# A change to a kernel

A Trainium2 kernel in raw Bass. Each change is traced through the code before it is run; then its result is given, and at the end why.

## The inputs

From the reference program:

~~~python
kernel_name = 'mk_adj_resnorm_d2_adj_r2_5b0937'
~~~

The reference program's inputs, by name, type and shape:

~~~text
x: float32 [16, 512, 128]
adj: float32 [512, 512]
L0_gnn_W1: float32 [256, 128]
L0_gnn_b1: float32 [256]
L0_gnn_g1: float32 [256]
L0_gnn_be1: float32 [256]
L0_gnn_W2: float32 [128, 256]
L0_gnn_b2: float32 [128]
L0_gnn_g2: float32 [128]
L0_gnn_be2: float32 [128]
L1_gnn_alpha_train: float32 [512]
L1_gnn_w: float32 [128, 128]
L1_gnn_d: float32 [128]
L1_gnn_fc_in_w: float32 [128, 128]
L1_gnn_fc_in_b: float32 [128]
~~~

## The kernel

This version passes the check below. Parts that the changes do not touch are left out, as marked.

~~~python
from contextlib import ExitStack
from math import comb
import concourse.bass as bass
from concourse import mybir
F32 = mybir.dt.float32
F32R = mybir.dt.float32r
ALU = mybir.AluOpType
ACT = mybir.ActivationFunctionType
AX = mybir.AxisListType
P = 128
EPS = 1e-5
STEPS = 8
DT = 1.0 / STEPS
def gnn_kernel(nc, x, adj, W1, b1, g1, be1, W2, b2, g2, be2, alpha, w, d, fin_w, fin_b, out):
    B, N, D = x.shape
    H = W1.shape[0]
    T = N // P
    FH = H // P
    GB = 4
    NG = B // GB
# ... lines 21 to 24 left out
    with ExitStack() as ctx:
# ... lines 26 to 34 left out
        zT = at("zT", 0, [P, FH, B, N])
        oT = zT[:, 0]
# ... lines 37 to 40 left out
        diag_t = at("diag_t", 56, [P, T, P])
        A_sum = at("A_sum", 54, [P, N])
        junk = at("junk", 44, [P, T, N])
        UT_hi = at("UT_hi", 32, [P, 2, 3, N], F32R)
        UT_lo = at("UT_lo", 44, [P, 2, 3, N], F32R)
        x1_hi = at("x1_hi", 56, [P, 2, N], F32R)
        x1_lo = at("x1_lo", 60, [P, 2, N], F32R)
        PT_hi = at("PT_hi", 64, [P, T, N], F32R)
        PT_lo = at("PT_lo", 72, [P, T, N], F32R)
        P2_hi = at("P2_hi", 80, [P, T, N], F32R)
        P2_lo = at("P2_lo", 88, [P, T, N], F32R)
        Ah_hi = at("Ah_hi", 96, [P, T, N], F32R)
        Ah_lo = at("Ah_lo", 104, [P, T, N], F32R)
        P3_hi = at("P3_hi", 96, [P, T, N], F32R)
        P3_lo = at("P3_lo", 104, [P, T, N], F32R)
        Pn_hi = at("Pn_hi", 112, [P, T, T, P], F32R)
        Pn_lo = at("Pn_lo", 120, [P, T, T, P], F32R)
        Z2_hi = at("Z2_hi", 112, [P, T, GB, D], F32R)
        Z2_lo = at("Z2_lo", 120, [P, T, GB, D], F32R)
        X_hi = at("X_hi", 128, [P, 2, N], F32R)
# ... lines 61 to 63 left out
        A_n = at("A_n", 144, [P, T, N])
        h_hi = at("h_hi", 128, [P, 2, FH, 2, N], F32R)
        h_lo = at("h_lo", 144, [P, 2, FH, 2, N], F32R)
        V_hi = at("V_hi", 128, [P, T, GB * D], F32R)
        V_lo = at("V_lo", 136, [P, T, GB * D], F32R)
        Z01 = at("Z01", 144, [P, T, GB, 2, D])
        Pn_32 = at("Pn_32", 152, [P, T, T, P])
        X = at("X", 160, [P, 4, N])
# ... lines 72 to 75 left out
        Z2 = at("Z2", 201, [P, T, D])
        V_32 = at("V_32", 168, [P, 2, GB * D])
        y_out = at("y_out", 172, [P, T, GB, D])
        G_hi = at("G_hi", 181.5, [P, 3, 3, D], F32R)
        G_lo = at("G_lo", 186, [P, 3, 3, D], F32R)
        ZB = at("ZB", 190.5, [P, T, 3 * D])
# ... lines 82 to 86 left out
        ident = at("ident", 200.5, [P, P])
# ... lines 88 to 93 left out
        vecT = at("vecT", 204, [P, 16])
        st1 = at("st1", 204.25, [P, FH, B, 6])
        st2 = at("st2", 205, [P, B, 6])
        c_row = at("c_row", 201, [P, N])
        ones_c = at("ones_c", 205.5, [P, 2])
# ... lines 99 to 101 left out
        c_hl = at("c_hl", 206.5, [P, T, 2], F32R)
# ... lines 103 to 105 left out
        B1, G1, BE1, B2, G2, BE2, DV, FB = 0, 2, 4, 6, 7, 8, 9, 10
# ... lines 107 to 111 left out
        mvx, sdx, rsx, nmx = small2[:, 0:8], small2[:, 8:12], small2[:, 12:16], small2[:, 16:20]
        c2, ms, sq_warm = small2[:, 20:24], small2[:, 24:28], small2[:, 28:29]
        mvy, sdy, rsy, nmy = ([small3[:, 20 * i + a:20 * i + z] for i in range(2)]
                              for a, z in ((0, 8), (8, 12), (12, 16), (16, 20)))
        wide = [ctx.enter_context(nc.psum_tensor(f"banks{2 * i}", [P, 2, 512], F32)) for i in range(4)]
        bank = [wide[i // 2][:, i % 2] for i in range(8)]
        def sem(name):
            return ctx.enter_context(nc.semaphore(name))
        adj_in, vec_in, w_in, w12_in, f_in, alpha_in = (sem(n) for n in (
            "adj_in", "vec_in", "w_in", "w12_in", "f_in", "alpha_in"))
        x_in = [sem(f"x_in{i}") for i in range(4)]
        out_sent = [sem(f"out_sent{t}") for t in range(T)]
        id_zero, id_ready, consts_ready = sem("id_zero"), sem("id_ready"), sem("consts_ready")
        vec_tr, w_tr, w12_tr, vec_ready, wT_ready, W_hi_ready, W_ready = (sem(n) for n in (
# ... lines 126 to 131 stand in the diff
        R_mm, R_ready = sem("R_mm"), sem("R_ready")
        X_hi_ready, X_split, agg_done, ag_hi_ready, agg_split = (sem(n) for n in (
            "X_hi_ready", "X_split", "agg_done", "ag_hi_ready", "agg_split"))
        z_done, z_stored, bn_link, bn_sq, bn_sd = (sem(n) for n in ("z_done", "z_stored", "bn_link", "bn_sq", "bn_sd"))
        bn1_ready, bn2_ready = sem("bn1_ready"), sem("bn2_ready")
        h_ready, h_hi_ready, h_hi_act, h_split, o_done, o_stored = (sem(n) for n in (
            "h_ready", "h_hi_ready", "h_hi_act", "h_split", "o_done", "o_stored"))
        PT_tr, PT_hi_ready, PT_ready = sem("PT_tr"), sem("PT_hi_ready"), sem("PT_ready")
        P2_mm, P2_hi_ready, P2_ready = sem("P2_mm"), sem("P2_hi_ready"), sem("P2_ready")
        P3_mm, P3_hi_ready, P3_ready = sem("P3_mm"), sem("P3_hi_ready"), sem("P3_ready")
        F_mm, F_evac = sem("F_mm"), sem("F_evac")
        G_hi_ready, G_ready = sem("G_hi_ready"), sem("G_ready")
        c_link, c2_mm, c2_row, c2_ready = sem("c_link"), sem("c2_mm"), sem("c2_row"), sem("c2_ready")
        zb_link, ZB_ready = sem("zb_link"), sem("ZB_ready")
# ... lines 146 to 154 stand in the diff
        HEAD = 4
# ... lines 156 to 161 stand in the diff
        def _(sp):
            sp.dma_start(al_in, alpha.rearrange("(p t) -> p t", t=T)).then_inc(alpha_in, 16)
            sp.dma_start(A_n[:], adj_v).then_inc(adj_in, 16)
# ... lines 165 to 177 left out
            with sp.Fori(1, B // 4) as i:
                for s in range(4):
                    sp.wait_ge(X_split, i * 4 + (s - 3))
                    sp.dma_start(X[:, s], x_v[i * 4 + s]).then_inc(x_in[s], 16)
# ... lines 182 to 197 stand in the diff
        def _(pool):
            pool.memset(ident[:], 0.0).then_inc(id_zero, 1)
            pool.memset(vec[:], 0.0).then_inc(id_zero, 1)
            pool.wait_ge(id_zero, 2)
            pool.affine_select(out=ident[:], in_=ident[:], compare_op=ALU.not_equal, fill=1.0, base=0,
                               pattern=[[-1, P]], channel_multiplier=1).then_inc(id_ready, 1)
            pool.memset(ones_c[:], 1.0)
# ... lines 205 to 210 stand in the diff
                                          c_n[:, t:t + 1], 1.0, ALU.mult, ALU.mult)
            last.then_inc(pool_link, 1)
            link += 1
# ... lines 214 to 258 left out
        def _(act):
            act.wait_ge(alpha_in, 16)
            act.activation(al, al_in, ACT.Sigmoid).then_inc(al_ready, 1)
            act.wait_ge(consts_ready, 1)
            act.activation(sq_warm, eps_t, ACT.Sqrt)
            act.wait_ge(adj_in, 16)
# ... lines 265 to 279 stand in the diff
            act.wait_ge(w12_tr, 1)
            act.activation(W1_hi[:], bank[5][:, 0:H], ACT.Copy)
            act.activation(W2_hi[:].rearrange("p f d -> p (f d)"), bank[5][:, H:2 * H], ACT.Copy).then_inc(W_hi_ready, 1)
            act.sem_inc(z_stored, 4)
            act.wait_ge(vec_ready, 1)
            def extra(key):
# ... lines 286 to 288 left out
                act.wait_ge(F_mm, j + 1)
                for m in range(3 * (j % 3), 3 * (j % 3) + 3):
                    k = STEPS - m
# ... lines 292 to 305 stand in the diff
                                   bias=vecT[:, B1 + f:B1 + f + 1]).then_inc(z_stored, 1)
                if head:
                    extra((b, "h"))
# ... lines 309 to 320 left out
            act.activation(v1e, mv1.rearrange("p (f two) -> p f two", two=2)[:, :, 1], ACT.Sqrt,
                           bias=eps_t).then_inc(bn_sd, 1)
            def relu(j, s):
                for f in (1, 0):
                    z = zT[:, f, bass.ds(j * 2, 2), :]
# ... lines 326 to 356 stand in the diff
            def affine(c, s):
                act.activation(y_T[:, s % 2], oT[:, c, :], ACT.Identity, bias=t2, scale=s2).then_inc(y_ready, 1)
            def root(c):
                act.wait_ge(x_mom, c + 1)
                act.activation(sdx, mvx.rearrange("p (t two) -> p t two", two=2)[:, :, 1], ACT.Sqrt,
                               bias=eps_t).then_inc(x_sd, 1)
            def normalize(c, s):
                act.wait_ge(x_norm, c + 1)
                for t in range(T):
                    part = X[:, s % 4, t * D:(t + 1) * D]
                    last = act.activation(part, part, ACT.Identity, bias=nmx[:, t:t + 1], scale=rsx[:, t:t + 1])
                last.then_inc(x1_ready, 1)
            def x1_high(c, s):
# ... lines 370 to 379 stand in the diff
                    root(c + 1)
                u_high(c, s, 1)
# ... lines 382 to 392 stand in the diff
                    act.activation(V_hi[:, t], V_32[:, t % 2], ACT.Copy).then_inc(V_hi_ready, 1)
            def out_root(g, t):
                act.wait_ge(y_mom, g * T + (t + 1))
                act.activation(sdy[t % 2], mvy[t % 2].rearrange("p (t two) -> p t two", two=2)[:, :, 1], ACT.Sqrt,
                               bias=eps_t).then_inc(y_sd, 1)
            def out_normalize(g, t):
                act.wait_ge(y_norm, g * T + (t + 1))
                for s in range(GB):
                    part = y_out[:, t, s]
# ... lines 402 to 418 stand in the diff
            stage_u(1, 1)
            with act.Fori(0, NG - 1) as g:
                for s in range(GB):
                    stage_z(g * GB + s, s)
                    stage_u(g * GB + (s + 2), s + 2)
# ... lines 424 to 454 stand in the diff
            dve.reciprocal(dinv, sd).then_inc(dinv_ready, 1)
            dve.wait_ge(dinv_ready, 1)
            for t in (0, 2):
                dve.tensor_scalar(A2[:, t], A_n[:, t].rearrange("p (q u) -> p u q", u=T), dinv[:, t:t + 1],
# ... lines 459 to 469 left out
            dve.wait_ge(wT_ready, 1)
            dve.tensor_scalar(wTd[:], wT[:], d_cl, None, ALU.mult).then_inc(wT_ready, 1)
# ... lines 472 to 477 stand in the diff
                                                in1=c_d[:, t:t + 1], op0=ALU.mult, op1=ALU.add)
            last.then_inc(c_link, 1)
            dve.wait_ge(c_link, 1)
            dve.tensor_copy(c_hl[:, :, 0], c1).then_inc(c_link, 1)
# ... lines 482 to 489 left out
            dve.tensor_tensor(W1_lo[:], bank[5][:, 0:H], W1_hi[:].bitcast(F32), ALU.subtract).then_inc(W_ready, 1)
            dve.tensor_tensor(W2_lo[:].rearrange("p f d -> p (f d)"), bank[5][:, H:2 * H],
                              W2_hi[:].rearrange("p f d -> p (f d)").bitcast(F32), ALU.subtract).then_inc(W_ready, 1)
            dve.wait_ge(R_mm, 1)
# ... lines 494 to 500 stand in the diff
                if kind == "R":
                    a, z, n = powers[j]
# ... lines 503 to 518 stand in the diff
                if not more:
                    last.then_inc(bn_link, 1)
                if head:
                    extra((b, "h"))
            for s in range(HEAD):
                layer1(s, s, head=True)
# ... lines 525 to 536 stand in the diff
                last = dve.bn_aggr(mv1[:, 2 * f:2 * f + 2], st1[:, f].rearrange("p b k -> p (b k)"))
            last.then_inc(bn_sq, 1)
            pt_low(T - 1)
# ... lines 540 to 544 left out
            dve.tensor_tensor(ms[:, 0:FH], mv1.rearrange("p (f two) -> p f two", two=2)[:, :, 0], s1,
                              ALU.mult).then_inc(bn_link, 1)
            dve.wait_ge(bn_link, 5)
            dve.tensor_tensor(t1, vecT[:, BE1:BE1 + FH], ms[:, 0:FH], ALU.subtract).then_inc(bn1_ready, 1)
# ... lines 549 to 590 stand in the diff
            dve.reciprocal(rstd2, v2e).then_inc(bn_link, 1)
            dve.wait_ge(bn_link, 7)
            dve.tensor_tensor(s2, rstd2, vecT[:, G2:G2 + 1], ALU.mult).then_inc(bn_link, 1)
            dve.wait_ge(bn_link, 8)
            dve.tensor_tensor(ms[:, 2:3], mv2[:, 0:1], s2, ALU.mult).then_inc(bn_link, 1)
            dve.wait_ge(bn_link, 9)
# ... lines 597 to 603 stand in the diff
            def moments(c, s, x_wait):
                dve.wait_ge(x_in[s % 4], x_wait)
                dve.wait_ge(y_tr, c + 1)
                dve.tensor_tensor(X[:, s % 4], X[:, s % 4], bank[0], ALU.add).then_inc(r_ready, 1)
# ... lines 608 to 616 left out
            def norm_scale(c):
                dve.wait_ge(x_sd, c + 1)
                dve.reciprocal(rsx, sdx).then_inc(x_rstd, 1)
                dve.wait_ge(x_rstd, c + 1)
                dve.scalar_tensor_tensor(out=nmx, in0=mvx.rearrange("p (t two) -> p t two", two=2)[:, :, 0],
                                         scalar=-1.0, in1=rsx, op0=ALU.mult, op1=ALU.mult).then_inc(x_norm, 1)
            def x1_low(c, s):
                dve.wait_ge(x1_hi_ready, c + 1)
# ... lines 625 to 659 stand in the diff
                dve.tensor_tensor(V_lo[:, t], V_32[:, t % 2], V_hi[:, t].bitcast(F32),
                                  ALU.subtract).then_inc(V_split, 1)
            def stage_v(g):
                for t in range(T):
                    if t >= 2:
                        dve.wait_ge(V_split, g * T + (t - 1))
                    dve.wait_ge(V_done, g * T + (t + 1))
                    dve.tensor_tensor(V_32[:, t % 2].rearrange("p (s d) -> p s d", d=D),
                                      bank[6 + t % 2].rearrange("p (s d) -> p s d", d=D), Z01[:, t, :, 1],
                                      ALU.add).then_inc(V_sum, 1)
                    if t:
                        v_low(g, t - 1)
                v_low(g, T - 1)
            def out_scale(g, t):
                dve.wait_ge(y_sd, g * T + (t + 1))
                dve.reciprocal(rsy[t % 2], sdy[t % 2]).then_inc(y_rstd, 1)
# ... lines 676 to 682 stand in the diff
                    dve.tensor_tensor(y_out[:, t], bank[6 + t % 2].rearrange("p (s d) -> p s d", d=D),
                                      Z01[:, t, :, 0], ALU.add).then_inc(q_ready, 1)
                    dve.wait_ge(q_ready, g * T + (t + 2))
                    for s in range(GB):
                        last = dve.bn_stats(st_y[:, s], y_out[:, t, s])
                    last.then_inc(ys_link, 1)
                    dve.wait_ge(ys_link, g * T + (t + 1))
                    dve.nop(nofuse=True)
# ... lines 691 to 705 stand in the diff
            with dve.Fori(0, NG - 1) as g:
                for s in range(GB):
                    stage_z(g * GB + s, s, (s > 0, s > 0))
                    stage_u(g * GB + (s + 2), s + 2, (g + (x2 + 1 + (s + 3) // 4)) * 16, carry=True)
                flush(g * GB + GB, GB)
                stage_v(g)
                stage_f(g)
            g = NG - 1
# ... lines 714 to 724 stand in the diff
                pe.matmul(dst, w_hi, m_hi, start=first, stop=False)
                pe.matmul(dst, w_hi, m_lo, start=False, stop=False)
                return pe.matmul(dst, w_lo, m_hi, start=False, stop=last)
# ... lines 728 to 769 left out
            def extra(key):
# ... lines 771 to 774 left out
                if kind == "R":
                    a, lhs, need = {2: (1, 1, 1), 3: (1, 2, 4), 5: (1, 4, 5)}[j]
# ... lines 777 to 804 left out
            for s in range(4):
# ... lines 806 to 818 left out
                elif s == 2:
                    pe.wait_ge(PT_ready, 1)
                    p_transposed(2)
            def power(dst, u, parts, src_hi, src_lo):
                for t in parts:
# ... lines 824 to 840 stand in the diff
                for e in range(2):
# ... lines 842 to 931 stand in the diff
                    stage_u(g * GB + (s + 2), s + 2)
                stage_v(g)
                stage_f(g)
            g = NG - 1
            for s in range(GB):
# ... lines 937 to 943 stand in the diff
def kernel(**inputs):
    import numpy as _np
# ... lines 946 to 958 left out
~~~

## The check

Each version is built for the chip and then run in the instruction-level simulator with its race detector on. The run must end, and the outputs must be finite and agree with the reference within bounds. A version can fail by a data race, a semaphore race, a deadlock, NaN or inf, wrong values, a read of memory that it has not written, or a refusal by the build. The simulator fills memory that was never written with NaN and refuses most reads of bytes that still belong to an earlier tile.

## Change 1, to the kernel above

~~~diff
--- before.py
+++ after.py
@@ -126,6 +126,7 @@
             "vec_tr", "w_tr", "w12_tr", "vec_ready", "wT_ready", "W_hi_ready", "W_ready"))
         A_sum_ready, cs_done, rs_ready, deg_link, deg_ready, sd_ready, dinv_ready = (sem(n) for n in (
             "A_sum_ready", "cs_done", "rs_ready", "deg_link", "deg_ready", "sd_ready", "dinv_ready"))
+        diag_ready = sem("diag_ready")
         A2_scaled, A2_ready, Ah_tr, Ah_hi_ready, Ah_ready = (sem(n) for n in (
             "A2_scaled", "A2_ready", "Ah_tr", "Ah_hi_ready", "Ah_ready"))
         al_ready, cn_ready, pool_link, Pn_ready = sem("al_ready"), sem("cn_ready"), sem("pool_link"), sem("Pn_ready")
@@ -146,9 +147,11 @@
         y_ready, y_tr, r_ready, xs_link, x_mom, x_sd, x_rstd, x_norm, x1_ready, x1_hi_ready, x1_split = (sem(n) for n in (
             "y_ready", "y_tr", "r_ready", "xs_link", "x_mom", "x_sd", "x_rstd", "x_norm", "x1_ready", "x1_hi_ready",
             "x1_split"))
+        x1_first = sem("x1_first")
         U_done, U_hi_ready, U_split = sem("U_done"), sem("U_hi_ready"), sem("U_split")
         Z_done, Z_stored, Z2_hi_ready, Z2_split = sem("Z_done"), sem("Z_stored"), sem("Z2_hi_ready"), sem("Z2_split")
         V_done, V_sum, V_hi_ready, V_split = sem("V_done"), sem("V_sum"), sem("V_hi_ready"), sem("V_split")
+        last_ready = sem("last_ready")
         F_done, q_ready, ys_link, y_mom, y_sd, y_rstd, y_norm, out_ready = (sem(n) for n in (
             "F_done", "q_ready", "ys_link", "y_mom", "y_sd", "y_rstd", "y_norm", "out_ready"))
         block = ctx.enter_context(nc.Block())
@@ -156,6 +159,9 @@
         PAIRS = B // 2
         EXTRA = {(0, "a"): ("R", 2), (0, "h"): ("R", 3), (1, "a"): ("R", 5), (1, "h"): ("F", 0), (2, "a"): ("F", 1),
                  (2, "h"): ("F", 2), (3, "a"): ("F", 3), (3, "h"): ("F", 4), (4, "h"): ("F", 5)}
+        U_bank = lambda j: bank[(0, 2, 3)[j]]
+        Z_bank = lambda t: bank[(4, 5, 1, 4)[t]]
+        P3_bank = lambda u: bank[(0, 2, 3, 6)[u]]
         PT_bank = lambda u: bank[7 - u % 2]
         extra_bank = lambda key: bank[6 + list(EXTRA).index(key) % 2]
         @block.sync
@@ -182,16 +188,19 @@
             for s in range(4):
                 sp.wait_ge(X_split, B - 3 + s)
                 sp.dma_start(X[:, s], x_v[s]).then_inc(x_in[s], 16)
-            def send(g):
-                for t in range(T):
-                    sp.wait_ge(out_ready, g * T + (t + 1))
+            def send(g, end=False):
+                for t in range(T):
+                    if end and t == T - 1:
+                        sp.wait_ge(last_ready, 1)
+                    else:
+                        sp.wait_ge(out_ready, g * T + (t + 1))
                     sp.dma_start(out_v[:, bass.ds(g * GB, GB), t, :], y_out[:, t]).then_inc(out_sent[t], 16)
             with sp.Fori(1, NG) as g:
                 for s in range(4):
                     sp.wait_ge(U_done, (g * 4 + (s - 3)) * 3)
                     sp.dma_start(X[:, s], x_v[g * 4 + s]).then_inc(x_in[s], 16)
                 send(g - 1)
-            send(NG - 1)
+            send(NG - 1, end=True)
             for t in range(T):
                 sp.wait_ge(out_sent[t], 16 * (NG + 1))
         @block.gpsimd
@@ -205,6 +214,11 @@
             pool.memset(eps_t, EPS).then_inc(consts_ready, 1)
             link = 0
             pool.wait_ge(adj_in, 16)
+            pool.wait_ge(id_ready, 1)
+            for t in range(T):
+                last = pool.tensor_tensor(diag_t[:, t], A_n[:, t].rearrange("p (q u) -> p u q", u=T)[:, t], ident[:],
+                                          ALU.mult)
+            last.then_inc(diag_ready, 1)
             pool.wait_ge(cn_ready, 2)
             for t in range(T):
                 last = pool.tensor_scalar(Pn_32[:, t], A_n[:, t].rearrange("p (q u) -> p u q", u=T),
@@ -265,15 +279,15 @@
             for t in range(T):
                 last = act.activation(junk[:, t], A_n[:, t], ACT.Copy, accum_out=rs[:, t:t + 1])
             last.then_inc(rs_ready, 1)
+            for b in range(2):
+                act.wait_ge(x_in[b], 16)
+                act.activation(X_hi[:, b], X[:, b], ACT.Copy).then_inc(X_hi_ready, 1)
             act.wait_ge(deg_ready, 1)
             act.activation(sd, deg, ACT.Sqrt).then_inc(sd_ready, 1)
             act.wait_ge(dinv_ready, 1)
             for t in (1, 3):
                 act.activation(A2[:, t], A_n[:, t].rearrange("p (q u) -> p u q", u=T), ACT.Copy,
                                scale=dinv[:, t:t + 1]).then_inc(A2_scaled, 1)
-            for b in range(2):
-                act.wait_ge(x_in[b], 16)
-                act.activation(X_hi[:, b], X[:, b], ACT.Copy).then_inc(X_hi_ready, 1)
             for t in range(T):
                 act.wait_ge(Ah_tr, t + 1)
                 act.activation(Ah_hi[:, t], bank[t], ACT.Copy, scale=dinv[:, t:t + 1]).then_inc(Ah_hi_ready, 1)
@@ -292,14 +306,19 @@
                     dst = G_32[:, k % 3, k // 3] if j < 3 else g_row[:, k % 3, (k // 3) * D:(k // 3 + 1) * D]
                     act.activation(dst, extra_bank(key)[:, (m % 3) * D:(m % 3 + 1) * D], ACT.Copy,
                                    scale=float(comb(STEPS, k))).then_inc(F_evac, 1)
-            def layer1(b, s, x_wait, more=True, head=False):
+            def agg_high(b, s):
                 act.wait_ge(agg_done, b + 1)
                 act.activation(ag_hi[:, s % 2], bank[s % 2], ACT.Copy).then_inc(ag_hi_ready, 1)
+            def layer1(b, s, x_wait, more=True, head=False):
+                if s != 3 or more:
+                    agg_high(b, s)
                 if more:
                     act.wait_ge(x_in[(s + 2) % 4], x_wait)
                     act.activation(X_hi[:, s % 2], X[:, (s + 2) % 4], ACT.Copy).then_inc(X_hi_ready, 1)
                 if head:
                     extra((b, "a"))
+                if s == 2 and not more:
+                    agg_high(B - 1, 3)
                 for f in range(FH):
                     act.wait_ge(z_done, b * FH + (f + 1))
                     act.activation(zT[:, f, b, :], bank[2 + FH * (s % 2) + f], ACT.Identity,
@@ -326,31 +345,40 @@
                     act.activation(z, z, ACT.Relu, bias=t1[:, f:f + 1], scale=s1[:, f:f + 1]).then_inc(h_ready, 1)
             def h_high(j, s):
                 act.wait_ge(h_ready, j * 2 + 1)
-                act.activation(h_hi[:, s, 1, 1], zT[:, 1, j * 2 + 1, :], ACT.Copy).then_inc(h_hi_act, 1)
+                act.nop(nofuse=True)
+                act.activation(h_hi[:, s, 1], zT[:, 1, bass.ds(j * 2, 2), :], ACT.Copy).then_inc(h_hi_act, 1)
             def store_o(j, s):
                 act.wait_ge(o_done, j + 1)
                 act.activation(oT[:, bass.ds(j * 2, 2), :], wide[2 + s][:], ACT.Identity,
                                bias=vecT[:, B2:B2 + 1]).then_inc(o_stored, 1)
             act.wait_ge(bn1_ready, 1)
             act.sem_inc(o_stored, 2)
+            def p2_high(t):
+                act.wait_ge(P2_mm, t + 1)
+                act.activation(P2_hi[:, t], bank[t], ACT.Copy).then_inc(P2_hi_ready, 1)
             for s in range(2):
                 relu(s, s)
                 h_high(s, s)
-            for t in range(T):
-                act.wait_ge(P2_mm, t + 1)
-                act.activation(P2_hi[:, t], bank[t], ACT.Copy).then_inc(P2_hi_ready, 1)
+                p2_high(s)
             def p3_high(t):
                 act.wait_ge(P3_mm, t + 1)
-                act.activation(P3_hi[:, t], bank[t], ACT.Copy).then_inc(P3_hi_ready, 1)
-            with act.Fori(0, PAIRS // 2 - 1) as i:
+                act.activation(P3_hi[:, t], P3_bank(t), ACT.Copy).then_inc(P3_hi_ready, 1)
+            def pairs(i, s):
+                relu(i * 2 + (s + 2), s)
+                store_o(i * 2 + s, s)
+                h_high(i * 2 + (s + 2), s)
+            for s in range(2):
+                pairs(0, s)
+                p2_high(s + 2)
+            with act.Fori(1, PAIRS // 2 - 1) as i:
                 for s in range(2):
-                    relu(i * 2 + (s + 2), s)
-                    store_o(i * 2 + s, s)
-                    h_high(i * 2 + (s + 2), s)
+                    pairs(i, s)
             store_o(PAIRS - 2, 0)
             p3_high(0)
-            p3_high(1)
-            store_o(PAIRS - 1, 1)
+            for e in range(2):
+                act.wait_ge(o_done, PAIRS + e)
+                act.activation(oT[:, B - 2 + e, :], wide[3][:, e], ACT.Identity,
+                               bias=vecT[:, B2:B2 + 1]).then_inc(o_stored, 1)
             act.wait_ge(bn_sq, 2)
             act.activation(v2e, mv2[:, 1:2], ACT.Sqrt, bias=eps_t).then_inc(bn_sd, 1)
             act.wait_ge(bn2_ready, 1)
@@ -370,10 +398,9 @@
                 act.wait_ge(x1_ready, c + 1)
                 act.activation(x1_hi[:, s % 2], X[:, s % 4], ACT.Copy).then_inc(x1_hi_ready, 1)
             def u_high(c, s, j):
-                act.wait_ge(U_done, c * 3 + (j + 1))
-                act.activation(UT_hi[:, s % 2, j], bank[1 + j], ACT.Copy).then_inc(U_hi_ready, 1)
+                act.wait_ge(U_done, c * 3 + (j + 2) % 3 + 1)
+                act.activation(UT_hi[:, s % 2, j], U_bank(j), ACT.Copy).then_inc(U_hi_ready, 1)
             def stage_u(c, s, nxt=True, nxt2=True):
-                u_high(c, s, 0)
                 if nxt2:
                     affine(c + 2, s)
                 if nxt:
@@ -382,11 +409,16 @@
                 if nxt:
                     normalize(c + 1, s + 1)
                 u_high(c, s, 2)
+                u_high(c, s, 0)
                 if nxt:
                     x1_high(c + 1, s + 1)
             def stage_z(c, s):
-                act.wait_ge(Z_stored, c * T + (T + 2))
+                act.wait_ge(Z_stored, c * T + (T + 4))
                 act.activation(Z2_hi[:, :, s % GB, :], Z2[:], ACT.Copy).then_inc(Z2_hi_ready, 1)
+            def stage_z_last():
+                for t in range(T):
+                    act.wait_ge(Z_stored, (B - 1) * T + (t + 5))
+                    act.activation(Z2_hi[:, t, GB - 1, :], Z2[:, t], ACT.Copy).then_inc(Z2_hi_ready, 1)
             def stage_v(g):
                 for t in range(T):
                     act.wait_ge(V_sum, g * T + (t + 1))
@@ -402,17 +434,22 @@
                     last = act.activation(part, part, ACT.Identity, bias=nmy[t % 2][:, s:s + 1],
                                           scale=rsy[t % 2][:, s:s + 1])
                 last.then_inc(out_ready, 1)
-            def stage_f(g):
-                for t in range(T):
+            def stage_f(g, end=False):
+                for t in range(T):
+                    if end and t == T - 1:
+                        out_normalize(g, t - 1)
                     out_root(g, t)
-                    if t:
+                    if t and not (end and t == T - 1):
                         out_normalize(g, t - 1)
-                out_normalize(g, T - 1)
+                if not end:
+                    out_normalize(g, T - 1)
             affine(0, 0)
             affine(1, 1)
+            p3_high(1)
+            root(0)
             p3_high(2)
-            root(0)
-            normalize(0, 0)
+            act.wait_ge(x1_first, 1)
+            act.sem_inc(x1_ready, 1)
             x1_high(0, 0)
             p3_high(3)
             stage_u(0, 0)
@@ -424,31 +461,27 @@
                 stage_v(g)
                 stage_f(g)
             g = NG - 1
-            for s in range(GB):
+            for s in range(GB - 1):
                 stage_z(g * GB + s, s)
                 if s < 2:
                     stage_u(g * GB + s + 2, s + 2, nxt=s < 1, nxt2=False)
+            stage_z_last()
             stage_v(g)
-            stage_f(g)
+            stage_f(g, end=True)
         @block.vector
         def _(dve):
             dve.wait_ge(adj_in, 16)
             dve.reduce_sum(A_sum[:], A_n[:].rearrange("p t m -> p m t"), AX.X).then_inc(A_sum_ready, 1)
-            dve.wait_ge(id_ready, 1)
-            for t in range(T):
-                last = dve.tensor_tensor(diag_t[:, t], A_n[:, t].rearrange("p (q u) -> p u q", u=T)[:, t], ident[:],
-                                         ALU.mult)
-            last.then_inc(deg_link, 1)
-            dve.wait_ge(deg_link, 1)
+            dve.wait_ge(diag_ready, 1)
             dve.reduce_sum(dg, diag_t[:], AX.X).then_inc(deg_link, 1)
             dve.wait_ge(rs_ready, 1)
-            dve.wait_ge(deg_link, 2)
+            dve.wait_ge(deg_link, 1)
             dve.tensor_tensor(cs, rs, dg, ALU.subtract).then_inc(deg_link, 1)
             dve.wait_ge(al_ready, 1)
             dve.tensor_scalar(c_n, al, DT * 0.5, None, ALU.mult).then_inc(cn_ready, 1)
             dve.tensor_scalar(c_d, al, -DT * 0.5, 1.0 - DT, ALU.mult, ALU.add).then_inc(cn_ready, 1)
             dve.wait_ge(cs_done, 1)
-            dve.wait_ge(deg_link, 3)
+            dve.wait_ge(deg_link, 2)
             dve.scalar_tensor_tensor(out=deg, in0=bank[4][:, 0:T], scalar=1.0, in1=cs, op0=ALU.add,
                                      op1=ALU.add).then_inc(deg_ready, 1)
             dve.wait_ge(sd_ready, 1)
@@ -472,6 +505,7 @@
             for b in range(2):
                 dve.wait_ge(X_hi_ready, b + 1)
                 dve.tensor_tensor(X_lo[:, b], X[:, b], X_hi[:, b].bitcast(F32), ALU.subtract).then_inc(X_split, 1)
+            dve.sem_inc(agg_split, 2)
             dve.wait_ge(cn_ready, 2)
             for t in range(T):
                 last = dve.scalar_tensor_tensor(out=c1[:, t:t + 1], in0=rs[:, t:t + 1], scalar=c_n[:, t:t + 1],
@@ -494,7 +528,6 @@
             dve.tensor_scalar(Rp[:, 1], bank[7][:, 0:D], DT, None, ALU.mult).then_inc(R_ready, 1)
             dve.tensor_scalar(Rp[:, 0], ident[:], 1.0, None, ALU.mult).then_inc(R_ready, 1)
             dve.tensor_scalar(b_bc[:], ident[:], 0.0, vecT[:, FB:FB + 1], ALU.mult, ALU.add).then_inc(R_ready, 1)
-            dve.sem_inc(agg_split, 2)
             powers = {2: (2, 3, 2), 3: (3, 5, 3), 5: (5, 9, 4)}
             def extra(key):
                 kind, j = EXTRA.get(key, ("", 0))
@@ -503,16 +536,26 @@
                     dve.wait_ge(R_mm, n)
                     dve.tensor_copy(Rp[:, a:z].rearrange("p m d -> p (m d)"),
                                     extra_bank(key)[:, 0:(z - a) * D]).then_inc(R_ready, 1)
-            def layer1(b, s, more=True, head=False):
+            def pt_low(t):
+                dve.wait_ge(PT_hi_ready, t + 1)
+                dve.tensor_tensor(PT_lo[:, t], PT_bank(t), PT_hi[:, t].bitcast(F32), ALU.subtract).then_inc(PT_ready, 1)
+            def agg_low(b, s):
                 dve.wait_ge(ag_hi_ready, b + 1)
                 dve.tensor_tensor(ag_lo[:, s % 2], bank[s % 2], ag_hi[:, s % 2].bitcast(F32),
                                   ALU.subtract).then_inc(agg_split, 1)
+            def layer1(b, s, more=True, head=False):
+                if s != 3 or more:
+                    agg_low(b, s)
                 if more:
                     dve.wait_ge(X_hi_ready, b + 3)
                     dve.tensor_tensor(X_lo[:, s % 2], X[:, (s + 2) % 4], X_hi[:, s % 2].bitcast(F32),
                                       ALU.subtract).then_inc(X_split, 1)
                 if head:
                     extra((b, "a"))
+                if s == 2 and not more:
+                    agg_low(B - 1, 3)
+                if not more:
+                    pt_low(s - 1)
                 for f in range(FH):
                     dve.wait_ge(z_stored, b * FH + (f + 1 + 4))
                     last = dve.bn_stats(st1[:, f, b, :], zT[:, f, b, :])
@@ -525,12 +568,9 @@
             with dve.Fori(1, B // 4 - 1) as i:
                 for s in range(4):
                     layer1(i * 4 + s, s)
-            def pt_low(t):
-                dve.wait_ge(PT_hi_ready, t + 1)
-                dve.tensor_tensor(PT_lo[:, t], PT_bank(t), PT_hi[:, t].bitcast(F32), ALU.subtract).then_inc(PT_ready, 1)
             for s in range(4):
-                if s:
-                    pt_low(s - 1)
+                if s == 1:
+                    pt_low(0)
                 layer1(B - 4 + s, s, more=s < 2)
             dve.wait_ge(bn_link, 2)
             for f in range(FH):
@@ -549,42 +589,46 @@
             def split_h(j, s, o_wait=None):
                 if o_wait is not None:
                     dve.wait_ge(o_done, o_wait)
-                dve.wait_ge(h_ready, j * 2 + 1)
-                dve.tensor_copy(h_hi[:, s, 1, 0], zT[:, 1, j * 2, :])
                 dve.wait_ge(h_ready, j * 2 + 2)
                 dve.tensor_copy(h_hi[:, s, 0], zT[:, 0, bass.ds(j * 2, 2), :]).then_inc(h_hi_ready, 1)
                 dve.wait_ge(h_hi_ready, j + 1)
-                dve.wait_ge(h_hi_act, j + 1)
                 for f in range(FH):
+                    if f == 1:
+                        dve.wait_ge(h_hi_act, j + 1)
                     last = dve.tensor_tensor(h_lo[:, s, f], zT[:, f, bass.ds(j * 2, 2), :],
                                              h_hi[:, s, f].bitcast(F32), ALU.subtract)
                 last.then_inc(h_split, 1)
-            def stats_o(j, s, end=False):
+            def stats_o(j, s):
                 dve.wait_ge(o_stored, j + 3)
                 for e in range(2):
-                    last = dve.bn_stats(st2[:, j * 2 + e, :], oT[:, j * 2 + e, :])
-                if end:
-                    last.then_inc(bn_link, 1)
-            split_h(0, 0)
-            dve.wait_ge(c2_mm, 1)
-            dve.tensor_copy(c_row[0:2], bank[6][0:2]).then_inc(c2_row, 1)
-            split_h(1, 1)
-            dve.wait_ge(c2_mm, 2)
-            dve.tensor_copy(c2, bank[7][:, 0:T]).then_inc(c2_ready, 1)
-            for t in range(T):
+                    dve.bn_stats(st2[:, j * 2 + e, :], oT[:, j * 2 + e, :])
+            def p2_low(t):
                 dve.wait_ge(P2_hi_ready, t + 1)
                 dve.tensor_tensor(P2_lo[:, t], bank[t], P2_hi[:, t].bitcast(F32), ALU.subtract).then_inc(P2_ready, 1)
+            for s in range(2):
+                split_h(s, s)
+                p2_low(s)
             def p3_low(t):
                 dve.wait_ge(P3_hi_ready, t + 1)
-                dve.tensor_tensor(P3_lo[:, t], bank[t], P3_hi[:, t].bitcast(F32), ALU.subtract).then_inc(P3_ready, 1)
-            with dve.Fori(0, PAIRS // 2 - 1) as i:
+                dve.tensor_tensor(P3_lo[:, t], P3_bank(t), P3_hi[:, t].bitcast(F32), ALU.subtract).then_inc(P3_ready, 1)
+            for s in range(2):
+                split_h(s + 2, s, s + 1)
+                stats_o(s, s)
+                p2_low(s + 2)
+            dve.wait_ge(c2_mm, 1)
+            dve.tensor_copy(c_row[0:2], bank[1][0:2]).then_inc(c2_row, 1)
+            with dve.Fori(1, PAIRS // 2 - 1) as i:
                 for s in range(2):
                     split_h(i * 2 + (s + 2), s, i * 2 + (s + 1))
                     stats_o(i * 2 + s, s)
+            dve.wait_ge(c2_mm, 2)
+            dve.tensor_copy(c2, bank[3][:, 0:T]).then_inc(c2_ready, 1)
             stats_o(PAIRS - 2, 0)
             p3_low(0)
-            p3_low(1)
-            stats_o(PAIRS - 1, 1, end=True)
+            for e in range(2):
+                dve.wait_ge(o_stored, PAIRS + 2 + e)
+                last = dve.bn_stats(st2[:, B - 2 + e, :], oT[:, B - 2 + e, :])
+            last.then_inc(bn_link, 1)
             dve.wait_ge(bn_link, 6)
             dve.bn_aggr(mv2, st2[:].rearrange("p b k -> p (b k)")).then_inc(bn_sq, 1)
             dve.wait_ge(bn_sd, 2)
@@ -597,7 +641,7 @@
             dve.tensor_tensor(t2, vecT[:, BE2:BE2 + 1], ms[:, 2:3], ALU.subtract).then_inc(bn2_ready, 1)
             dve.sem_inc(r_ready, 1)
             dve.sem_inc(U_split, 3)
-            dve.sem_inc(Z_stored, 2)
+            dve.sem_inc(Z_stored, 4)
             dve.sem_inc(q_ready, 1)
             for t in range(T):
                 dve.sem_inc(out_sent[t], 16)
@@ -625,35 +669,44 @@
                 dve.tensor_tensor(x1_lo[:, s % 2], X[:, s % 4], x1_hi[:, s % 2].bitcast(F32),
                                   ALU.subtract).then_inc(x1_split, 1)
             def u_low(c, s, j):
-                dve.wait_ge(U_hi_ready, c * 3 + (j + 1))
-                dve.tensor_tensor(UT_lo[:, s % 2, j], bank[1 + j], UT_hi[:, s % 2, j].bitcast(F32),
+                dve.wait_ge(U_hi_ready, c * 3 + (j + 2) % 3 + 1)
+                dve.tensor_tensor(UT_lo[:, s % 2, j], U_bank(j), UT_hi[:, s % 2, j].bitcast(F32),
                                   ALU.subtract).then_inc(U_split, 1)
             def stage_u(c, s, x_wait=None, carry=False):
-                u_low(c, s, 0)
                 if x_wait is not None:
                     moments(c + 1, s + 1, x_wait)
                     norm_scale(c + 1)
                 u_low(c, s, 1)
+                u_low(c, s, 2)
                 if not carry:
-                    u_low(c, s, 2)
+                    u_low(c, s, 0)
                     if x_wait is not None:
                         x1_low(c + 1, s + 1)
-            def stage_z(c, s, rest=(False, False)):
+            def z2_low_tile(t):
+                dve.wait_ge(Z2_hi_ready, B + t)
+                dve.tensor_tensor(Z2_lo[:, t, GB - 1, :], Z2[:, t], Z2_hi[:, t, GB - 1, :].bitcast(F32),
+                                  ALU.subtract).then_inc(Z2_split, 1)
+            def stage_z(c, s, rest=(False, False), end=False):
                 for t in range(T):
                     if t == 1 and rest[0]:
-                        u_low(c + 1, s + 1, 2)
+                        u_low(c + 1, s + 1, 0)
                     if t == 2 and rest[1]:
                         x1_low(c + 2, s + 2)
                     dve.wait_ge(Z_done, c * T + (t + 1))
-                    dve.tensor_tensor(Z01[:, t, s % GB].rearrange("p a d -> p (a d)"), bank[4 + t % 2][:, 0:2 * D],
+                    dve.tensor_tensor(Z01[:, t, s % GB].rearrange("p a d -> p (a d)"), Z_bank(t)[:, 0:2 * D],
                                       ZB[:, t, 0:2 * D], ALU.add)
-                    dve.tensor_tensor(Z2[:, t], bank[4 + t % 2][:, 2 * D:3 * D], ZB[:, t, 2 * D:3 * D],
+                    dve.tensor_tensor(Z2[:, t], Z_bank(t)[:, 2 * D:3 * D], ZB[:, t, 2 * D:3 * D],
                                       ALU.add).then_inc(Z_stored, 1)
+                    if end and t:
+                        z2_low_tile(t - 1)
+                if end:
+                    z2_low_tile(T - 1)
+                    return
                 dve.wait_ge(Z2_hi_ready, c + 1)
                 dve.tensor_tensor(Z2_lo[:, :, s % GB, :], Z2[:], Z2_hi[:, :, s % GB, :].bitcast(F32),
                                   ALU.subtract).then_inc(Z2_split, 1)
             def flush(c, s):
-                u_low(c + 1, s + 1, 2)
+                u_low(c + 1, s + 1, 0)
                 x1_low(c + 2, s + 2)
             def v_low(g, t):
                 dve.wait_ge(V_hi_ready, g * T + (t + 1))
@@ -676,7 +729,7 @@
                 dve.wait_ge(y_rstd, g * T + (t + 1))
                 dve.scalar_tensor_tensor(out=nmy[t % 2], in0=mvy[t % 2].rearrange("p (t two) -> p t two", two=2)[:, :, 0],
                                          scalar=-1.0, in1=rsy[t % 2], op0=ALU.mult, op1=ALU.mult).then_inc(y_norm, 1)
-            def stage_f(g):
+            def stage_f(g, end=False):
                 for t in range(T):
                     dve.wait_ge(F_done, g * T + (t + 1))
                     dve.wait_ge(out_sent[t], (g + 1) * 16)
@@ -691,15 +744,29 @@
                     for s in range(GB):
                         last = dve.bn_aggr(mvy[t % 2][:, 2 * s:2 * s + 2], st_y[:, s])
                     last.then_inc(y_mom, 1)
-                    if t:
+                    if t and not (end and t == T - 1):
                         out_scale(g, t - 1)
+                    if end and t == T - 2:
+                        out_scale(g, t)
                 out_scale(g, T - 1)
+                if end:
+                    dve.wait_ge(y_norm, NG * T)
+                    for s in range(GB):
+                        part = y_out[:, T - 1, s]
+                        last = dve.tensor_scalar(part, part, rsy[1][:, s:s + 1], nmy[1][:, s:s + 1], ALU.mult, ALU.add)
+                    last.then_inc(last_ready, 1)
             x2 = B // 4
             moments(0, 0, (x2 + 1) * 16)
+            p3_low(1)
+            norm_scale(0)
+            dve.wait_ge(x_norm, 1)
+            for t in range(T):
+                part = X[:, 0, t * D:(t + 1) * D]
+                last = dve.tensor_scalar(part, part, rsx[:, t:t + 1], nmx[:, t:t + 1], ALU.mult, ALU.add)
+            last.then_inc(x1_first, 1)
             p3_low(2)
-            norm_scale(0)
+            x1_low(0, 0)
             p3_low(3)
-            x1_low(0, 0)
             stage_u(0, 0, (x2 + 1) * 16)
             stage_u(1, 1, (x2 + 1) * 16)
             dve.wait_ge(ZB_ready, 1)
@@ -714,11 +781,11 @@
             for s in range(GB):
                 if s:
                     dve.wait_ge(Z2_split, g * GB + s)
-                stage_z(g * GB + s, s, (s in (1, 2), s == 1))
+                stage_z(g * GB + s, s, (s in (1, 2), s == 1), end=s == GB - 1)
                 if s < 2:
                     stage_u(g * GB + s + 2, s + 2, (x2 + NG) * 16 if s < 1 else None, carry=True)
             stage_v(g)
-            stage_f(g)
+            stage_f(g, end=True)
         @block.tensor
         def _(pe):
             def split_mm(dst, w_hi, w_lo, m_hi, m_lo, first, last):
@@ -824,17 +891,6 @@
                     last = split_mm(dst, Pn_hi[:, t, u], Pn_lo[:, t, u], src_hi[:, t], src_lo[:, t],
                                     t == 0, t == T - 1)
                 return last
-            pe.wait_ge(PT_ready, T)
-            pe.wait_ge(agg_split, B + 2)
-            for u in range(T):
-                if u == 2:
-                    pe.wait_ge(z_stored, FH * (B - 1) + 4)
-                power(bank[u], u, range(T), PT_hi, PT_lo).then_inc(P2_mm, 1)
-            pe.wait_ge(c_link, 3)
-            for t in range(T):
-                pe.matmul(bank[6][0:2], c_hl[:, t], PT_hi[:, t], start=t == 0, stop=False)
-                last = pe.matmul(bank[6][0:2], c_hl[:, t], PT_lo[:, t], start=False, stop=t == T - 1)
-            last.then_inc(c2_mm, 1)
             def project(j, s):
                 pe.wait_ge(h_split, j + 1)
                 pe.wait_ge(o_stored, j + 1)
@@ -842,90 +898,117 @@
                     for f in range(FH):
                         last = split_mm(wide[2 + s][:, e], W2_hi[:, f], W2_lo[:, f], h_hi[:, s, f, e],
                                         h_lo[:, s, f, e], f == 0, f == FH - 1)
+                    if j == PAIRS - 1 and e == 0:
+                        last.then_inc(o_done, 1)
                 last.then_inc(o_done, 1)
+            def p_square(u):
+                for t in range(T):
+                    if u == 0:
+                        pe.wait_ge(PT_ready, t + 1)
+                    last = power(bank[u], u, (t,), PT_hi, PT_lo)
+                last.then_inc(P2_mm, 1)
+            pe.wait_ge(agg_split, B + 2)
+            p_square(0)
+            p_square(1)
+            pe.wait_ge(z_stored, FH * (B - 1) + 4)
+            p_square(2)
             pe.wait_ge(z_stored, FH * B + 4)
             for j in range(PAIRS):
-                if j == 1:
-                    pe.wait_ge(c2_ready, 1)
                 project(j, j % 2)
                 if j == 0:
+                    p_square(3)
+                elif j == 1:
+                    pe.wait_ge(P2_ready, 2)
+                    pe.wait_ge(c_link, 3)
+                    for t in range(T):
+                        pe.matmul(bank[1][0:2], c_hl[:, t], PT_hi[:, t], start=t == 0, stop=False)
+                        last = pe.matmul(bank[1][0:2], c_hl[:, t], PT_lo[:, t], start=False, stop=t == T - 1)
+                    last.then_inc(c2_mm, 1)
+                elif j == 2:
+                    pe.wait_ge(P2_ready, T)
                     pe.wait_ge(c2_row, 1)
                     for u in range(T):
-                        last = pe.matmul(bank[7][:, u:u + 1], c_row[0:2, u * P:(u + 1) * P], ones_c[0:2, 0:1],
+                        last = pe.matmul(bank[3][:, u:u + 1], c_row[0:2, u * P:(u + 1) * P], ones_c[0:2, 0:1],
                                          start=True, stop=True)
                     last.then_inc(c2_mm, 1)
-                if 2 <= j < 6:
-                    pe.wait_ge(P2_ready, T)
-                    u, half = (j - 2) // 2, j % 2
-                    last = power(bank[u], u, (2 * half, 2 * half + 1), P2_hi, P2_lo)
+                elif j == 3 or j == 4:
+                    half = j - 3
+                    last = power(P3_bank(0), 0, (2 * half, 2 * half + 1), P2_hi, P2_lo)
                     if half:
                         last.then_inc(P3_mm, 1)
-            power(bank[2], 2, range(T), P2_hi, P2_lo).then_inc(P3_mm, 1)
-            def y_nodes(c, s):
+            pe.wait_ge(c2_ready, 1)
+            power(P3_bank(1), 1, range(T), P2_hi, P2_lo).then_inc(P3_mm, 1)
+            power(P3_bank(2), 2, range(0, 2), P2_hi, P2_lo)
+            def y_nodes(c, s, later=True):
                 pe.wait_ge(y_ready, c + 1)
                 pe.wait_ge(r_ready, c + 1)
+                if later:
+                    pe.wait_ge(U_split, c * 3)
                 for t in range(T):
                     last = pe.transpose(bank[0][:, t * P:(t + 1) * P], y_T[:, s % 2, t * P:(t + 1) * P], ident[:])
                 last.then_inc(y_tr, 1)
-            def powers_of_x(c, s):
-                pe.wait_ge(x1_ready, c + 1)
-                pe.wait_ge(U_split, c * 3 + 1)
-                for t in range(T):
-                    last = pe.transpose(bank[1][:, t * P:(t + 1) * P], X[:, s % 4, t * D:(t + 1) * D], ident[:])
-                last.then_inc(U_done, 1)
+            def powers_of_x(c, s, nxt):
                 pe.wait_ge(x1_split, c + 1)
                 for j, (m_hi, m_lo) in enumerate(((PT_hi, PT_lo), (P2_hi, P2_lo))):
-                    pe.wait_ge(U_split, c * 3 + (j + 2))
+                    pe.wait_ge(U_split, c * 3 + (j + 1))
                     for t in range(T):
                         k = slice(t * D, (t + 1) * D)
                         last = split_mm(bank[2 + j], x1_hi[:, s % 2, k], x1_lo[:, s % 2, k], m_hi[:, t],
                                         m_lo[:, t], t == 0, t == T - 1)
                     last.then_inc(U_done, 1)
-            def stage_u(c, s, nxt=True):
+                pe.wait_ge(r_ready, c + (3 if nxt else 2))
+                for t in range(T):
+                    last = pe.transpose(bank[0][:, t * P:(t + 1) * P], X[:, s % 4, t * D:(t + 1) * D], ident[:])
+                last.then_inc(U_done, 1)
+            def stage_u(c, s, nxt=True, later=True):
                 if nxt:
-                    y_nodes(c + 1, s + 1)
-                powers_of_x(c, s)
+                    y_nodes(c + 1, s + 1, later)
+                powers_of_x(c, s, nxt)
             def stage_z(c, s):
                 pe.wait_ge(U_split, c * 3 + 6)
                 for t in range(T):
-                    pe.wait_ge(Z_stored, c * T + (t + 1))
+                    pe.wait_ge(Z_stored, c * T + (4, 2, 3, 5)[t])
                     k = slice(t * P, (t + 1) * P)
                     for j in range(3):
-                        last = split_mm(bank[4 + t % 2][:, 0:3 * D], UT_hi[:, s % 2, j, k], UT_lo[:, s % 2, j, k],
+                        last = split_mm(Z_bank(t)[:, 0:3 * D], UT_hi[:, s % 2, j, k], UT_lo[:, s % 2, j, k],
                                         G_hi[:, j].rearrange("p a d -> p (a d)"),
                                         G_lo[:, j].rearrange("p a d -> p (a d)"), j == 0, j == 2)
                     last.then_inc(Z_done, 1)
-            def times_p3(hi, lo, t, part_ready, need, done):
-                for u in range(T):
+            def times_p3(hi, lo, t, parts, part_ready, need, done):
+                for u in parts:
                     pe.wait_ge(part_ready, need(u))
                     k = slice(t * P, (t + 1) * P)
                     last = split_mm(bank[6 + t % 2], P3_hi[:, u, k], P3_lo[:, u, k], hi(u), lo(u), u == 0, u == T - 1)
-                last.then_inc(done, 1)
-            def stage_v(g):
-                for t in range(T):
+                if T - 1 in parts:
+                    last.then_inc(done, 1)
+            P3_STEPS = ((0, (0, 1, 2)), (1, (0, 1, 2)), (0, (3,)), (1, (3,)), (2, range(T)), (3, range(T)))
+            def stage_v(g, end=False):
+                for t, parts in P3_STEPS:
                     if t >= 2:
                         pe.wait_ge(V_sum, g * T + (t - 1))
                     else:
                         pe.wait_ge(q_ready, g * T + 1)
                     times_p3(lambda u: Z2_hi[:, u].rearrange("p s d -> p (s d)"),
-                             lambda u: Z2_lo[:, u].rearrange("p s d -> p (s d)"), t, Z2_split,
-                             lambda u: g * GB + GB, V_done)
+                             lambda u: Z2_lo[:, u].rearrange("p s d -> p (s d)"), t, parts, Z2_split,
+                             lambda u: g * GB + (GB + (u if end else 0)), V_done)
             def stage_f(g):
-                for t in range(T):
+                for t, parts in P3_STEPS:
                     if t >= 2:
                         pe.wait_ge(q_ready, g * T + t)
                     else:
                         pe.wait_ge(V_sum, g * T + (t + 3))
-                    times_p3(lambda u: V_hi[:, u], lambda u: V_lo[:, u], t, V_split, lambda u: g * T + (u + 1), F_done)
+                    times_p3(lambda u: V_hi[:, u], lambda u: V_lo[:, u], t, parts, V_split,
+                             lambda u: g * T + (u + 1), F_done)
             pe.wait_ge(bn2_ready, 1)
-            pe.wait_ge(P3_ready, 2)
-            y_nodes(0, 0)
-            power(bank[3], 3, range(T), P2_hi, P2_lo).then_inc(P3_mm, 1)
+            pe.wait_ge(P3_ready, 1)
+            y_nodes(0, 0, later=False)
+            power(P3_bank(2), 2, range(2, T), P2_hi, P2_lo).then_inc(P3_mm, 1)
+            power(P3_bank(3), 3, range(T), P2_hi, P2_lo).then_inc(P3_mm, 1)
+            pe.wait_ge(P3_ready, 3)
+            pe.wait_ge(G_ready, 1)
+            stage_u(0, 0, later=False)
+            stage_u(1, 1)
             pe.wait_ge(P3_ready, T)
-            pe.wait_ge(G_ready, 1)
-            stage_u(0, 0)
-            stage_u(1, 1)
-            pe.wait_ge(ZB_ready, 1)
             with pe.Fori(0, NG - 1) as g:
                 for s in range(GB):
                     stage_z(g * GB + s, s)
@@ -937,7 +1020,7 @@
                 stage_z(g * GB + s, s)
                 if s < 2:
                     stage_u(g * GB + s + 2, s + 2, nxt=s < 1)
-            stage_v(g)
+            stage_v(g, end=True)
             stage_f(g)
 _ORDER = ["x", "adj", "L0_gnn_W1", "L0_gnn_b1", "L0_gnn_g1", "L0_gnn_be1", "L0_gnn_W2", "L0_gnn_b2", "L0_gnn_g2",
           "L0_gnn_be2", "L1_gnn_alpha_train", "L1_gnn_w", "L1_gnn_d", "L1_gnn_fc_in_w", "L1_gnn_fc_in_b"]
~~~

### Trace

**Step 1. The hunks, in order.**
- New semaphores: diag_ready, x1_first, last_ready.
- Bank maps: U 0,2,3; Z 4,5,1,4; P3 0,2,3,6.
- SP: the last tile of the last send waits on last_ready.
- Pool takes the diag_t product; deg_link counts drop by one.
- ACT: the first two X_hi copies move before `deg_ready`. agg_high(B-1) is pulled forward. h_high writes both halves of h_hi f=1. P2 copies move among the pairs. The last o pair is stored per bank.
- ACT layer 2: u_high order becomes 1,2,0. The first normalize moves to DVE. The last Z2 split goes per tile, and the output tail is reordered.
- DVE mirrors all of this. `sem_inc(agg_split, 2)` moves earlier, Z_stored is seeded with 4, and the last output tile is normalized on DVE.
- PE: P2 squares, c2 and P3 are interleaved with project. U0 goes last in bank 0. The V/F steps are split. The ZB_ready wait goes.

**Step 2. Diagonal on Pool.** Pool waits adj_in and id_ready, writes `diag_t`, then increments diag_ready. DVE waits diag_ready before `reduce_sum(dg, diag_t...)`. All operands are SBUF, legal for GpSimd. deg_link runs 1 (dg), 2 (cs), and the waits ask 1 and 2. dinv and the rest follow deg_ready as before.

**Step 3. Early X_hi and agg_split.** ACT waits `x_in[b]` before reading X, and DVE waits X_hi_ready. The earlier `sem_inc(agg_split, 2)` is a sequencer step and proves no completed read of bank 0 or 1 for Ah_lo. Could PE overwrite bank 0 or 1 while Ah_lo is being read? The aggregation consumes Ah_lo, so it depends on Ah completion itself; its wait is in left-out lines.

**Step 4. End of layer 1.** At s=2, more=False, ACT does agg_high(B-2), then agg_high(B-1) into `ag_hi[:, 1]`. Its earlier reader is z(B-3). ACT's layer1(B-3) already waited `z_done` for that image, so the overwrite is ordered. DVE's ag_lo write follows ag_hi_ready. pt_low(0) stays ahead of layer1(B-3), pt_low(1) and pt_low(2) run inside s=2 and s=3, pt_low(3) afterwards, so PT_ready still counts 1 to 4 in order. PE's issue of agg(B-1) relative to p_transposed(3) is left out; printed p_transposed(2) needs only PT_ready 1.

**Step 5. P2 squares.** `agg_split, B + 2` frees banks 0 and 1. `z_stored, FH*(B-1)+4` means z of B-2 is stored, freeing banks 2 and 3, since odd B-1 uses 4 and 5. p_square(0) takes PT_ready 1..4, so banks 6 and 7 are read before project(1) writes them. Each bank has one group opened at t=0.

**Step 6. h split.** relu does f=1 first, so h_ready j*2+1 covers h_high's source. h_high(2,0) overwrites slot 0 read by project(0); `store_o` precedes it and waits `o_done, 1`. DVE waits h_hi_act before h_lo f=1, and PE waits h_split, which follows that wait.

**Step 7. c2 and P3.** After project(1), PE waits P2_ready 2, so bank 1 is free for c_row. DVE reaches its c2_mm 1 wait after p2_low(3), which needs only project(1) and p_square(3). After project(2), PE waits P2_ready 4 and c2_row; bank 3 is free. P3 tile 0 enters bank 0 at j=3,4. After the loop PE waits c2_ready, then fills banks 2 and 3. DVE takes c2 after its pair loop, which does not depend on that PE wait. No cycle appears.

**Step 8. Last o pair.** e=0 lifts o_done to PAIRS, e=1 to PAIRS+1; ACT waits those. o_stored starts at 2: after PAIRS-2 it is PAIRS+1, then PAIRS+2 and PAIRS+3, as DVE asks. ACT reads bank 6 while PE writes bank 7: different banks, so no collision. bn_link still gains one, for the wait on 6.

**Step 9. Layer 2 start.** y_nodes(0) waits P3_ready 1 (bank 0). DVE runs moments(0), p3_low(1), norm_scale(0) (root(0) follows p3_high(1) on ACT), waits x_norm 1, scales X[:,0], increments x1_first. ACT then supplies x1_ready 1 itself and runs x1_high. PE's P3 tiles 2 and 3 do not wait on x1. P3_ready 3 precedes stage_u(0), freeing banks 2 and 3; bank 6 is protected by P3_ready T before stage_v.

**Step 10. Dropped u_high in front of affine(c+2).** Is y_T[:, s%2] still read by y_nodes(c)? ACT has passed x_norm (or x1_first for c=0), which follows moments(c), which waited `y_tr, c + 1`. That orders it.

**Step 11. Bank 0 sharing.** y_nodes(c+1) waits U_split 3(c+1), and 3+3c is exactly all of c-1. U0 then waits r_ready c+3, set after moments(c+1) reads bank 0. The last image has nxt=False: r_ready c+2 and U_split 3c+2 do not cover U0 of B-2. Is this a race? PE also waits x1_split B. In DVE's stage_z(B-3), rest=(True,True): u_low(B-2,0) is at t=1 and x1_low(B-1) at t=2. DVE is a strict FIFO, and x1_split comes from the later instruction, so the read precedes it. Counts for j=1,2,0 map to 1,2,3 on ACT and DVE. SP's X reload waits all three U_done.

**Step 12. Z banks.** For image c, tile 0 waits cT+4 (all previous stored, bank 4), tile 1 cT+2, tile 2 cT+3, tile 3 cT+5 (tile 0 of c stored). Each matches the bank's last reader. For y_nodes(c+3), U_split 3c+9 is met by u_low(c+1,0) at t=1, or, when s=0, by flush (for c=0 by the u_low(1,1,0) in stage_u(1,1)). The last image gives Z2_hi_ready B..B+3 and Z2_split B..B+3, equal to the waits.

**Step 13. ZB_ready removal.** ZB is no operand on PE; DVE's adds read it, and `dve.wait_ge(ZB_ready, 1)` remains. PE's G operands are guarded by G_ready.

**Step 14. V and F steps.** Order t0(0-2), t1(0-2), t0(3), t1(3) alternates banks 6 and 7, with one open group per bank; increments come t0, t1, t2, t3. V_sum and q_ready waits match the earlier readers.

**Step 15. Tail.** DVE out_scale(2) waits y_sd of root(2), which ACT issues after normalize(0). out_scale(3) overwrites rsy[1]; it waits root(3), which follows normalize(1) and (2). DVE then waits y_norm NG*T, scales y_out[:,3] and increments last_ready. SP waits that, and out_sent still totals 16(NG+1).

**Step 16. Weighing.** No printed line yields a fault. The riskiest new access is U0's transpose into bank 0 for the last image, closed by `x1_split` behind `u_low(c + 1, s + 1, 0)`. The left-out PE and ACT lines near PT keep some doubt. The forecast is a pass.

Verdict before the run: it passes the check (chance of passing: 77 in 100).

### Result

The version passed the check.

## Why change 1 passed

A near version failed with a data race:

~~~text
PsumBankConflict: PSUM bank conflict (core 0): PE WRITE(banks0) and the earlier DVE READ(banks0) both use PSUM bank 0, partitions 0-31, and nothing orders them: the earlier instruction is DVE instruction #181 and engine PE is only synchronized with DVE instructions through #179.
Prior Instruction I-1765 : DVE TensorTensor wait:S[y_tr]>=2 out=[dt.float32@X_84_set+512:[[2048, 128], [1, 512]]] in=[dt.float32@X_84_set+512:[[2048, 128], [1, 512]], dt.float32@banks0_set:[[1024, 128], [1, 512]]] op=AluOpType.add  update:S[r_ready]++1
[cut]
~~~

From that version to this one:

~~~diff
--- before.py
+++ after.py
@@ -957,5 +957,5 @@
                                         m_lo[:, t], t == 0, t == T - 1)
                     last.then_inc(U_done, 1)
-                pe.wait_ge(r_ready, c + (2 if nxt else 1))
+                pe.wait_ge(r_ready, c + (3 if nxt else 2))
                 for t in range(T):
                     last = pe.transpose(bank[0][:, t * P:(t + 1) * P], X[:, s % 4, t * D:(t + 1) * D], ident[:])
~~~

The easiest place to break was bank 0, which now holds both the y transposes and U0. In `stage_u(c)`, `y_nodes(c + 1)` fills bank 0. `moments(c + 1)` reads it in `dve.tensor_tensor(X[:, s % 4], X[:, s % 4], bank[0], ALU.add).then_inc(r_ready, 1)`. The U0 transpose then overwrites it.

The guard is `pe.wait_ge(r_ready, c + (3 if nxt else 2))`. `dve.sem_inc(r_ready, 1)` seeds the count, so `moments(c)` leaves c+2 and `moments(c + 1)` leaves c+3.

The near version waited for c+2, which `moments(c)` had already supplied. Its message names the DVE read: `wait:S[y_tr]>=2`, X at +512, bank 0, which is `moments(1, 1)`. The PE writer is not named; likely it is U0 of image 0, which waited only for 2. Its other waits do not help: `x1_split` 1 comes from `x1_low(0, 0)`, issued before `moments(1, 1)`, and the `U_split` waits of 1 and 2 are met by the seed of 3.

The deciding rule is in the message and in the Trainium skill's PSUM page: two engines may not touch one bank and quadrant unordered. The count comes from the code.

The trace in hindsight. The forecast was right. Step 11 decided it: "U0 then waits r_ready c+3, set after moments(c+1) reads bank 0" is the guard the near version lacked. 

Step 16 put the greatest risk on the last image, closed by `x1_split`; that holds, since `u_low(B-2, 0)` precedes `x1_low(B-1)` on DVE. The near run failed at the ordinary count instead.

Steps 3 and 4 rested partly on left-out PE lines (aggregation, `p_transposed(3)`), and step 13 on printed uses of ZB. The pass settles those doubts for the simulator; the chip was not run.

To carry over. When a change lets a second writer share a PSUM bank, recount the guarding semaphore from its seed and check that its value is reached only after the latest reader of that bank, not after the reader one trip earlier.
